# A change to a kernel

A Trainium2 kernel in raw Bass. Each change is traced through the code before it is run; then its result is given, and at the end why.

## The inputs

From the reference program:

~~~python
kernel_name = 'mk_recurrent_d1_jaxref_r4_e008f3'
_drawn_inputs = setup_inputs
def setup_inputs(seed: int=0):
    np.random.seed(seed)
    _w = jnp.asarray
    def _L0_attn_setup():
        import jax, jax.numpy as jnp
        import numpy as np
        D_MODEL = 256
        N_STATE = 256
        def _ssm_scan(A, B_x):
            a = jnp.broadcast_to(A, B_x.shape)
            def combine(c1, c2):
                a1, b1 = c1
                a2, b2 = c2
                return (a1 * a2, a2 * b1 + b2)
            _, h = jax.lax.associative_scan(combine, (a, B_x), axis=1)
            return h
        key = jax.random.key(seed)
        k_x, k_A, k_Bw, k_Bb, k_Cw, k_Cb = jax.random.split(key, 6)
        x = jax.random.normal(k_x, (8, 512, D_MODEL), dtype=jnp.float32)
        log_A = jax.random.normal(k_A, (N_STATE,), dtype=jnp.float32) * 0.1 - 1.0
        bnd_B = 1.0 / np.sqrt(D_MODEL)
        B_w = jax.random.uniform(k_Bw, (N_STATE, D_MODEL), minval=-bnd_B, maxval=bnd_B, dtype=jnp.float32)
        B_b = jax.random.uniform(k_Bb, (N_STATE,), minval=-bnd_B, maxval=bnd_B, dtype=jnp.float32)
        bnd_C = 1.0 / np.sqrt(N_STATE)
        C_w = jax.random.uniform(k_Cw, (D_MODEL, N_STATE), minval=-bnd_C, maxval=bnd_C, dtype=jnp.float32)
        C_b = jax.random.uniform(k_Cb, (D_MODEL,), minval=-bnd_C, maxval=bnd_C, dtype=jnp.float32)
        return {'x': x, 'log_A': log_A, 'B_w': B_w, 'B_b': B_b, 'C_w': C_w, 'C_b': C_b}
    _L0_attn_in = _L0_attn_setup()
    def _L0_ffn_setup():
        import jax, jax.numpy as jnp
        import numpy as np
        B, S, H, I, E, TOP_K = (1, 512, 256, 512, 8, 2)
        key = jax.random.key(seed)
        ks = jax.random.split(key, 6)
        x = jax.random.normal(ks[0], (B, S, H), dtype=jnp.float32)
        Wr = jax.random.normal(ks[1], (H, E), dtype=jnp.float32) * (1.0 / np.sqrt(H))
        br = jnp.zeros((E,), dtype=jnp.float32)
        W1 = jax.random.normal(ks[2], (E, H, I), dtype=jnp.float32) * (1.0 / np.sqrt(H))
        W3 = jax.random.normal(ks[3], (E, H, I), dtype=jnp.float32) * (1.0 / np.sqrt(H))
        W2 = jax.random.normal(ks[4], (E, I, H), dtype=jnp.float32) * (1.0 / np.sqrt(I))
        return {'x': x, 'Wr': Wr, 'br': br, 'W1': W1, 'W3': W3, 'W2': W2}
    _L0_ffn_in = _L0_ffn_setup()
    _d = {'L0_attn_x': _L0_attn_in['x'], 'L0_attn_log_A': _L0_attn_in['log_A'], 'L0_attn_B_w': _L0_attn_in['B_w'], 'L0_attn_B_b': _L0_attn_in['B_b'], 'L0_attn_C_w': _L0_attn_in['C_w'], 'L0_attn_C_b': _L0_attn_in['C_b'], 'L0_ffn_Wr': _L0_ffn_in['Wr'], 'L0_ffn_br': _L0_ffn_in['br'], 'L0_ffn_W1': _L0_ffn_in['W1'], 'L0_ffn_W3': _L0_ffn_in['W3'], 'L0_ffn_W2': _L0_ffn_in['W2']}
    _x0 = _d['L0_attn_x']
    _d['L0_attn_x'] = jax.random.normal(jax.random.fold_in(jax.random.key(seed), 1), (8, 1024, 256), dtype=_x0.dtype)
    del _x0
    return _d
def setup_inputs(seed=0):
    import zlib
    import numpy as np
    out = dict(_drawn_inputs(seed))
    spreads = {'L0_ffn_br': (0.0, 0.293)}
    factors = {'L0_attn_log_A': 64.0, 'L0_attn_B_b': 8.0, 'L0_attn_C_b': 6.491}
    for name, (base, spread) in spreads.items():
        noise = np.random.default_rng([zlib.crc32(name.encode()), seed]).standard_normal(out[name].shape)
        drawn = base * np.exp(spread * noise) if base else spread * noise
        out[name] = jnp.asarray(drawn.astype(out[name].dtype))
    for name, factor in factors.items():
        out[name] = (out[name] * factor).astype(out[name].dtype)
    return out
~~~

## The kernel

This version passes the check below. Parts that the changes do not touch are left out, as marked.

~~~python
from contextlib import ExitStack, contextmanager
import concourse.bass as bass
from concourse import mybir
P = 128
BATCH, SEQ, D = 8, 1024, 256
E, I = 8, 512
N_STATE = 256
EPS = 1e-5
T = BATCH * SEQ
TILES = T // P
CT = 4
CHUNKS = TILES // CT
CW = CT * P
KD = D // P
ROW = D + 2
KI = I // P
KN = N_STATE // P
TW = 2 * P
PAIR_TILES = 2 * T // TW
# ... lines 20 to 26 left out
W_COLS = 2 * KD * I + KI * D
W3_AT, W2_AT = KD * I, 2 * KD * I
W_PARTS = ((0, KD * I), (W3_AT, KD * I), (W2_AT, KI * D))
LO_AT = W2_AT
# ... lines 31 to 53 left out
def loop(eng, start, end, step):
    with eng.Fori(0, (end - start) // step) as n:
        yield n * step + start
def build(nc, x, log_A, B_w, B_b, C_w, C_b, Wr, br, W1, W3, W2, out):
    f32, f32r, bf16, i32 = mybir.dt.float32, mybir.dt.float32r, mybir.dt.bfloat16, mybir.dt.int32
    ALU, ACT, AX = mybir.AluOpType, mybir.ActivationFunctionType, mybir.AxisListType
    x_v = x.rearrange("b (j p) d -> p (b j) d", p=P)
    out_v = out.rearrange("b (j p) d -> p (b j) d", p=P)
    xn_rows = nc.dram_tensor("xn_rows", [T + TW, ROW], f32).ap()
    xn_v = xn_rows[0:T, 0:D].rearrange("(j p) d -> p j d", p=P)
    weights_v = xn_rows[0:T, D:ROW].rearrange("(j p) k -> p j k", p=P)
    y_rows = nc.dram_tensor("y_rows", [T + TW, D], f32).ap()
    y_v = y_rows[0:T, :].rearrange("(j p) d -> p j d", p=P)
    ctx = ExitStack()
    with ctx:
        def sb(name, shape, dt, where=ctx):
            return where.enter_context(nc.sbuf_tensor(name, shape, dt))
        def sem(name):
            return ctx.enter_context(nc.semaphore(name))
        x_kept = sb("x_kept", [P, LOADED_AGAIN[0] * CT, D], f32)
        h_sb = sb("h_sb", [P, BATCH * KN * SEQ], f32)
        ident = sb("ident", [P, P], f32)
        token_idx = sb("token_idx", [P, SLOT_TILES], i32)
        choice_of = sb("choice_of", [P, SLOT_TILES], f32)
        plan = sb("plan", [P, PLAN], i32)
        token_at = sb("token_at", [P, SLOT_TILES], i32)
        weights = sb("weights", [P, TILES, 2], f32)
        A_sb = sb("A_sb", [P, KN], f32)
        Bb_sb = sb("Bb_sb", [P, KN], f32)
        late_x = ExitStack()
        x_late = sb("x_late", [P, len(LOADED_AGAIN) * CT, D], f32, late_x)
        with ExitStack() as head:
            xnT = sb("xnT", [P, CHUNKS, KD, CW], f32, head)
            scratch = sb("scratch", [P, 2 * CT * D], f32, head)
            BwT = sb("BwT", [P, KD, N_STATE], f32, head)
            Wr_sb = sb("Wr_sb", [P, KD, E], f32, head)
            Wr_q = sb("Wr_q", [P, KD, Q], f32, head)
            stats = sb("stats", [P, 4, CT, 6], f32, head)
            meanvar = sb("meanvar", [P, CHUNKS, CT, 2], f32, head)
            rstd = sb("rstd", [P, CHUNKS, CT], f32, head)
            shift = sb("shift", [P, CHUNKS, CT], f32, head)
            br_sb = sb("br_sb", [P, E], f32, head)
            eps_sb = sb("eps_sb", [P, 1], f32, head)
            zero_bf = sb("zero_bf", [P, 2 * SLOT_TILES], bf16, head)
        with ExitStack() as mid:
# ... lines 99 to 109 stand in the diff
            ident_r = sb("ident_r", [P, P], f32r, mid)
        with ExitStack() as tail:
            pick = sb("pick", [P, P], f32r, tail)
            Cb_rows = sb("Cb_rows", [P, 2 * D], f32r, tail)
            Cb_raw = sb("Cb_raw", [P, D], f32, tail)
            Cw_raw = sb("Cw_raw", [P, KD, N_STATE], f32, tail)
            CwT = sb("CwT", [P, KN * D], f32, tail)
            pad_to_weights = sb("pad_to_weights", [P, W_COLS - 2 * KN * D - 3 * D - P], f32, tail)
            yy = sb("yy", [P, CHUNKS, CT * D], f32, tail)
        late_x.close()
        with ExitStack() as odd:
            odd_raw = sb("odd_raw", [P, W_COLS], f32, odd)
            odd_W = sb("odd_W", [P, 2 * W_COLS], f32r, odd)
            odd_xh = sb("odd_xh", [P, KD * P], f32r, odd)
            odd_xl = sb("odd_xl", [P, KD * P], f32r, odd)
            odd_h = sb("odd_h", [P, I], f32, odd)
            odd_hh = sb("odd_hh", [P, I], f32r, odd)
            odd_hl = sb("odd_hl", [P, I], f32r, odd)
            odd_y = sb("odd_y", [P, D], f32, odd)
            odd_y_low = sb("odd_y_low", [P, D], f32, odd)
            odd_xg = sb("odd_xg", [P, ROW], f32, odd)
        with ExitStack() as planning:
            odd_weights = sb("odd_weights", [P, 3 * W_COLS], f32, planning)
            plan_work = sb("plan_work", [P, 2 * KD * P + 3 * I], f32, planning)
        del pad_to_weights, odd_weights
        def x_of(c):
# ... lines 136 to 142 stand in the diff
            plan_cursor[0] += cols
            assert plan_cursor[0] <= plan_work.shape[1]
            return plan_work[:, at:at + cols]
        def xn_of(c):
            home = c - SECOND_USE + FIRST_USE if c >= SECOND_USE else c
            return h_sb[:, home * CT * D:(home + 1) * CT * D].rearrange("p (t d) -> p t d", t=CT)
        def wait_home(eng, c):
            if c == SECOND_USE:
                eng.wait_ge(xn_stored[FIRST_USE // 2], 32)
                eng.wait_ge(xnT_psum, FIRST_USE + CHUNKS - SECOND_USE)
        def wait_xn(eng, c):
            eng.wait_ge(xn_dve_ready, DVE_DONE[c])
            eng.wait_ge(xn_pool_ready, POOL_DONE[c])
            eng.wait_ge(xn_act_ready, ACT_DONE[c])
        zeros = xnT[:, 2, 0, 0:ROW]
        tab = [scratch[:, n * 512:(n + 1) * 512] for n in range(4)]
        cursor = [(BATCH - 1) * KN * SEQ]
        def late(cols, dt=f32):
            at = cursor[0]
            cursor[0] += cols
            assert cursor[0] <= BATCH * KN * SEQ
            v = h_sb[:, at:at + cols]
            return v if dt == f32 else v.bitcast(dt)
        Bw_raw = xnT[:, CHUNKS - 1, 0, :].rearrange("p (k d) -> p k d", k=KN)
        root, newton = xnT[:, CHUNKS - 1, 1, 0:TILES], xnT[:, CHUNKS - 1, 1, TILES:3 * TILES]
        before = late(P)
        ones = late(P)
        before_bf, ones_bf = late(P // 2, bf16), late(P // 2, bf16)
        iota_two = late(SLOT_TILES, bf16)
        iota_f = late(SLOT_TILES)
        token_val, edge_step = late(1), late(1)
        rank_desc = late(E)
        ENDS = PAIRS + 4
        slot_ends = tab[3][:, 2 * SLOT_TILES:2 * SLOT_TILES + ENDS]
        slot_ends_lo, slot_ends_hi = late(ENDS // 2, bf16), late(ENDS // 2, bf16)
        slot, edge = slot_ends[:, 0:PAIRS], slot_ends[:, PAIRS:ENDS]
        slot_lo, edge_lo = slot_ends_lo[:, 0:PAIRS], slot_ends_lo[:, PAIRS:ENDS]
        slot_hi, edge_hi = slot_ends_hi[:, 0:PAIRS], slot_ends_hi[:, PAIRS:ENDS]
        m1, m2 = late(TILES), late(TILES)
        key = tab[3][:, 512 - TILES:512]
        chosen = tab[3][:, 0:TILES * E // 2].bitcast(bf16)
        ends, starts, base = late(E), late(E), late(E)
        total_i = late(E, i32)
        logitsT = late(2 * CW)
        def one_hot_places(flat, tiles, cols):
            return flat[:, 0:tiles * 2 * cols].rearrange("p (n c k) -> p n c k", n=tiles, k=2)
# ... lines 189 to 209 left out
        bank = [ctx.enter_context(nc.psum_tensor(f"bank{n}", [P, 512], f32)) for n in range(8)]
# ... lines 211 to 213 left out
        ps_gate, ps_up, ps_xT, ps_y = (bank[0], bank[1]), (bank[2], bank[3]), bank[4], (bank[5], bank[7])
# ... lines 215 to 224 left out
        xn_dve_ready, xn_pool_ready, xn_act_ready = sem("xn_dve_ready"), sem("xn_pool_ready"), sem("xn_act_ready")
# ... lines 226 to 234 left out
        onehot_ready, onehot_used, table_psum, tables_ready = sem("onehot_ready"), sem("onehot_used"), sem("table_psum"), sem("tables_ready")
# ... lines 236 to 243 left out
        ident_r_ready = sem("ident_r_ready")
# ... lines 245 to 248 left out
        xT_psum, xh_ready, xl_ready = sem("xT_psum"), sem("xh_ready"), sem("xl_ready")
        gate_psum, up_psum, silu_ready, h_ready = sem("gate_psum"), sem("up_psum"), sem("silu_ready"), sem("h_ready")
        hh_ready, hl_ready = sem("hh_ready"), sem("hl_ready")
# ... lines 252 to 266 left out
        def w_part(n, low, of=W_sb):
            at, cols = W_PARTS[n]
            if n == 2:
                return of[:, 2 * at:2 * (at + cols)].rearrange("p (k s d) -> p k s d", k=KI, s=2)[:, :, low, :]
            return of[:, low * LO_AT + at:low * LO_AT + at + cols]
        def raw_part(n, of=raw):
            at, cols = W_PARTS[n]
            return of[:, at:at + cols].rearrange("p (k d) -> p k d", k=KI) if n == 2 else of[:, at:at + cols]
        W_v = (W1.rearrange("e (k p) i -> p e k i", p=P), W3.rearrange("e (k p) i -> p e k i", p=P),
               W2.rearrange("e (k p) d -> p e k d", p=P))
        def load_w(eng, n, e, to=raw):
            at, cols = W_PARTS[n]
            k = W_v[n].shape[2]
            source = W_v[n][:, e, :, :] if isinstance(e, int) else W_v[n][:, bass.ds(e, 1), :, :].rearrange("p e k i -> p (e k) i")
            return eng.dma_start(to[:, at:at + cols].rearrange("p (k i) -> p k i", k=k), source)
# ... lines 282 to 285 left out
        def _(eng):
# ... lines 287 to 297 left out
            def zero_rows():
# ... lines 299 to 302 left out
                for rows in (xn_rows, y_rows):
                    cols = rows.shape[1]
                    eng.dma_start(rows[T:T + TW, :].rearrange("(t p) d -> p t d", p=P),
                                  zeros[:, 0:cols].unsqueeze(1).broadcast_to([P, 2, cols])).then_inc(rows_zeroed, 16)
# ... lines 307 to 323 left out
            for n, (at, cols, b) in enumerate(LAST_PARTS):
                t, j = slice(at // D, (at + cols) // D), (CHUNKS - 1) * CT + at // D
                eng.wait_ge(out_ready, 2 * CHUNKS - 1 + n)
                eng.dma_start(out_v[:, j:j + cols // D, :], x_of(CHUNKS - 1)[:, t, :]).then_inc(out_stored, 16)
            eng.wait_ge(out_stored, 16 * (CHUNKS - 1 + len(LAST_PARTS)))
        @block.gpsimd
        def _(eng):
# ... lines 331 to 357 left out
            for c in range(CHUNKS):
                wait_apart(eng, rstd_ready, LN_GROUP[c] + 1)
                wait_home(eng, c)
                for t in POOL_TILES[c]:
                    last = eng.tensor_scalar(xn_of(c)[:, t, :], x_of(c)[:, t, :], meanvar[:, c, t, 0:1], rstd[:, c, t:t + 1],
                                             ALU.subtract, ALU.mult)
# ... lines 364 to 372 left out
            eng.tensor_tensor(w2, w2, w1, ALU.subtract).then_inc(weights_ready, 1)
            eng.wait_ge(pairs_ready, 1)
            def count(out, numbers, limits):
                n = numbers.shape[1]
                each = compared[:, 0:n * E].rearrange("p (n e) -> p n e", e=E)
                link(eng.tensor_tensor(each, numbers.unsqueeze(2).broadcast_to([P, n, E]),
                                       limits.unsqueeze(1).broadcast_to([P, n, E]), ALU.subtract))
# ... lines 380 to 395 left out
            def switches_of(a, b):
                now, just_now = switches[:, a + 1:b + 1], switches[:, a:b]
                switched = plan_f[:, SWITCH_AT + a:SWITCH_AT + b]
                link(eng.tensor_tensor(switched, now, just_now, ALU.subtract))
# ... lines 400 to 404 left out
            link(eng.tensor_tensor(pair_starts, pair_ends, pairs, ALU.subtract))
# ... lines 406 to 431 left out
            eng.tensor_tensor(token_step, token_step, trash, ALU.subtract).then_inc(token_step_ready, 1)
# ... lines 433 to 446 left out
            def odd_experts():
                link(eng.tensor_tensor(odds_before, odd_ends, odd_of, ALU.subtract))
# ... lines 449 to 456 left out
                link(eng.tensor_tensor(same, place.unsqueeze(2).broadcast_to([P, E, E]), place_of.unsqueeze(1).broadcast_to([P, E, E]), ALU.subtract))
# ... lines 458 to 489 left out
            def add_rows(rows, y):
                return eng.indirect_dma_start(out=y_rows, out_offset=rows, in_=y, in_offset=None, bounds_check=T + TW - 1, oob_is_err=True,
# ... lines 492 to 534 left out
        def _(eng):
# ... lines 536 to 540 left out
            def keep_xnT(c):
                eng.wait_ge(xnT_psum, c + 1)
                for k in range(KD):
                    last = eng.activation(xnT[:, c, k, :], bank[c % 2 * 2 + k][:, :], ACT.Copy)
                last.then_inc(xnT_ready, 1)
            def keep_logits(g):
# ... lines 547 to 549 left out
                eng.activation(logitsT[:, g % 2 * CW:(g % 2 + 1) * CW], ps_logitsT[:, :], ACT.Copy).then_inc(logitsT_ready, 1)
# ... lines 551 to 569 left out
            eng.activation(BwT[:, :, :], bank[5][:, :].rearrange("p (k n) -> p k n", k=KD), ACT.Copy).then_inc(BwT_ready, 1)
            eng.wait_ge(small_loaded, 64)
            eng.activation(Wr_q[:, :, 0:E], Wr_sb[:, :, :], ACT.Copy).then_inc(Wr_ready, 1)
# ... lines 573 to 597 left out
            keep_logits(CHUNKS // 4 - 1)
            for m in range(KN):
                keep_bx(BX_EARLY - 1, m)
            for pos in range(BX_EARLY, BX_BEFORE):
                if pos == BX_EARLY + 1:
                    eng.wait_ge(top2_ready, 2)
                    eng.activation(weights[:, :, 1], m2, ACT.Exp).then_inc(ratio_ready, 1)
                if pos == BX_EARLY + 2:
                    eng.activation(A_sb[:, :], A_sb[:, :], ACT.Sigmoid).then_inc(A_ready, 1)
                    eng.activation(shift[:, 0, 0:1], eps_sb[:, :], ACT.Silu)
                    eng.wait_ge(weights_ready, 1)
                    eng.dma_start(weights_v, weights[:, :, :], allow_slow_non_contiguous=True).then_inc(w_stored, 16)
                for m in range(KN):
                    keep_bx(pos, m)
            for pos in range(BX_BEFORE, BX_AFTER):
                for m in range(KN):
                    keep_bx(pos, m)
            def high(n):
                eng.activation(w_part(n, 0), raw_part(n), ACT.Copy).then_inc(w_high[n], 1)
            def switch_at(i):
                if isinstance(i, int) and i == XG_RING:
                    eng.wait_ge(plan_ready, 6)
                return planned(eng, SWITCH_AT + i, E - 1)
            def load_next(n, switch):
                e = planned(eng, PAIR_EXPERT_AT + switch, E - 1)
                wait_apart(eng, w_low[n], switch)
                load_w(eng, n, e).then_inc(raw_loaded[n], 16)
            def high_if(switch, n):
                with eng.If(switch > 0):
                    eng.wait_ge(raw_loaded[n], switch * 16 + 16)
                    high(n)
                    for m in ((), (0, 1), (2,))[n]:
                        load_next(m, switch + 1)
            eng.wait_ge(xn_dve_ready, DVE_DONE[CHUNKS - 1])
            eng.wait_ge(xn_pool_ready, POOL_DONE[CHUNKS - 1])
            eng.activation(ident_r[:, :], ident[:, :], ACT.Copy).then_inc(ident_r_ready, 1)
            eng.wait_ge(table_psum, 1)
            for n in range(3):
                eng.wait_ge(raw_loaded[n], 16)
                high(n)
            eng.wait_ge(tables_ready, 1)
            eng.wait_ge(choice_ready, 1)
            eng.wait_ge(plan_ready, 4)
            for pos in range(BX_AFTER, CHUNKS - 1):
                for m in range(KN):
                    keep_bx(pos, m)
# ... lines 644 to 650 stand in the diff
                eng.wait_ge(gate_psum, 2 * i + (n + 1))
                eng.activation(hbuf[:, n * 512:(n + 1) * 512], ps_gate[n][:, :], ACT.Silu).then_inc(silu_ready, 1)
            def h_high(i, r, n):
                eng.wait_ge(h_ready, 2 * i + (n + 1))
                eng.activation(hh[:, r, n * 512:(n + 1) * 512], hbuf[:, n * 512:(n + 1) * 512], ACT.Copy).then_inc(hh_ready, 1)
            def keep_y_low(i):
                eng.wait_ge(slot_weighed, i + 1)
                for t in range(2):
                    eng.activation(y_low[:, t, :], ps_y[t][:, D:2 * D], ACT.Identity, scale=w_slot[:, bass.ds(2 * i + t, 1)]).then_inc(y_low_ready, 1)
            def keep_C():
                eng.wait_ge(c_loaded, 48)
                eng.wait_ge(rows_cleared, 1)
                eng.activation(Cb_rows[CB_ROWS[1]:CB_ROWS[1] + 1, 0:D], Cb_raw[CB_ROWS[1]:CB_ROWS[1] + 1, :], ACT.Copy).then_inc(Cb_hi_ready, 1)
                for n in range(2):
                    eng.activation(Cb_rows[0:1, n * D:(n + 1) * D], Cb_raw[0:1, :], ACT.Copy).then_inc(Cb_ready, 1)
                eng.wait_ge(CwT_psum, 1)
                eng.activation(CwT[:, :], bank[6][:, :], ACT.Copy).then_inc(CwT_ready, 1)
            def odd_load(j):
                wait_apart(eng, odd_plan_ready, 1)
                if not isinstance(j, int) or j:
                    wait_apart(eng, odd_w_low, 3 * j)
                e = planned(eng, ODD_EXPERT_AT + j, E - 1)
                for n in range(3):
                    load_w(eng, n, e, odd_raw).then_inc(odd_raw_loaded, 16)
            def odd_high(j, n):
                eng.wait_ge(odd_raw_loaded, 48 * j + 48)
                eng.activation(w_part(n, 0, odd_W), raw_part(n, odd_raw), ACT.Copy).then_inc(odd_w_high, 1)
            def odd_piece(n, j):
                if n == 4:
                    eng.wait_ge(odd_xT_psum, j + 1)
                    eng.activation(odd_xh[:, :], ps_odd[:, 0:KD * P], ACT.Copy).then_inc(odd_xh_ready, 1)
                elif n in (5, 6):
                    eng.wait_ge(odd_up_psum, 2 * j + (n - 4))
                    eng.activation(odd_h[:, (n - 5) * D:(n - 4) * D], ps_odd[:, 0:D], ACT.Silu).then_inc(odd_silu_ready, 1)
                elif n == 7:
                    eng.wait_ge(odd_hT_psum, j + 1)
                    eng.activation(odd_hh[:, :], ps_odd[:, :], ACT.Copy).then_inc(odd_hh_ready, 1)
            def odd_keep_y_low(j):
                eng.wait_ge(odd_weighed, j + 1)
                eng.wait_ge(odd_done, j + 1)
                eng.activation(odd_y_low[:, :], ps_odd[:, D:2 * D], ACT.Identity, scale=w_slot[:, 2 * PAIR_TILES:2 * PAIR_TILES + 1]).then_inc(odd_y_low_ready, 1)
            def expert_step(i, n, y=True, gate=True, xT=True, odd=None, odd_ended=None):
                r = n % 2
                if y:
                    switch = switch_at(i)
                if xT:
                    switch_next = switch_at(i + 2)
                if y:
                    eng.wait_ge(tile_done, i)
                    keep_y_low(i - 1)
                    high_if(switch, 2)
                if odd_ended is not None:
                    odd_keep_y_low(odd_ended)
# ... lines 704 to 722 left out
            x_high(0, first_xh)
# ... lines 724 to 763 left out
        def _(eng):
# ... lines 765 to 804 left out
            def scale_one():
                while scaled[0] < can_scale[0] and not DVE_TILES[scaled[0]]:
                    scaled[0] += 1
                if scaled[0] < can_scale[0]:
                    c = scaled[0]
                    wait_home(eng, c)
                    for t in DVE_TILES[c]:
                        last = eng.tensor_scalar(xn_of(c)[:, t, :], x_of(c)[:, t, :], meanvar[:, c, t, 0:1], rstd[:, c, t:t + 1],
                                                 ALU.subtract, ALU.mult)
# ... lines 814 to 837 left out
            def top2(a, b):
# ... lines 839 to 849 left out
                eng.tensor_tensor(m2[:, at], m2[:, at], m1[:, at], ALU.subtract).then_inc(top2_ready, 1)
# ... lines 851 to 864 left out
            link(eng.tensor_tensor(T3, T0, counts, ALU.subtract))
# ... lines 866 to 870 left out
            link(eng.tensor_tensor(starts, ends, halves_of, ALU.subtract))
# ... lines 872 to 891 left out
            def one_hots(out, index, tiles, cols):
                iota = iota_two[:, 0:2 * cols].rearrange("p (c k) -> p c k", k=2).unsqueeze(1).broadcast_to([P, tiles, cols, 2])
                two = index.rearrange("p (n k) -> p n k", k=2).unsqueeze(2).broadcast_to([P, tiles, cols, 2])
# ... lines 895 to 899 left out
                def compare_hi():
                    one_hots(R_ring[r], slot_hi[:, at], BATCH_TILES, SLOT_TILES)
                link(one_hots(L_ring[r], slot_lo[:, at], BATCH_TILES, P), compare_hi)
                flat = L_ring[r].rearrange("p n c k -> p (n c k)")
                eng.tensor_scalar(flat, flat, token_val, None, ALU.mult).then_inc(onehot_ready, 1)
            def edge_tiles():
                one_hots(edge_R, edge_hi, 2, SLOT_TILES)
            link(one_hots(edge_L, edge_lo, 2, P), edge_tiles)
            last_edges = edge_L[:, 1, :, 1]
            eng.tensor_scalar(last_edges, last_edges, edge_step, None, ALU.mult).then_inc(edges_ready, 1)
            batch(0)
            eng.wait_ge(hist_psum, 1)
            eng.tensor_copy(hist, ps_hist[:, 0:SLOT_TILES]).then_inc(hist_ready, 1)
            batch(1)
            batch(2)
            eng.wait_ge(cum_psum, 1)
            link(eng.tensor_tensor_scan(t0, ones[:, 0:1].broadcast_to([P, SLOT_TILES]), ps_cum[:, SLOT_TILES:2 * SLOT_TILES], 0.0, ALU.mult, ALU.add))
            link(eng.tensor_tensor(t0, t0, ps_cum[:, SLOT_TILES:2 * SLOT_TILES], ALU.subtract))
            eng.tensor_tensor(cum, t0, ps_cum[:, 0:SLOT_TILES], ALU.add).then_inc(cum_ready, 1)
            for b in range(3, BATCHES):
                batch(b)
            eng.wait_ge(token_step_ready, 1)
            eng.wait_ge(table_psum, 1)
            first, second = ps_val[:, 0:SLOT_TILES], ps_val[:, SLOT_TILES:2 * SLOT_TILES]
            link(eng.tensor_copy(val, first))
            link(eng.tensor_tensor(val, val, second, ALU.add))
            link(eng.scalar_tensor_tensor(out=t0, in0=val, scalar=1.0, in1=token_step, op0=ALU.is_ge, op1=ALU.mult))
            link(eng.tensor_tensor(val, val, trash, ALU.add))
            eng.tensor_tensor(token_idx[:, :], t0, val, ALU.add).then_inc(tables_ready, 1)
            eng.tensor_scalar(choice_of[:, :], second, 1.0, None, ALU.is_ge).then_inc(choice_ready, 1)
            def low(n):
                eng.tensor_tensor(w_part(n, 1), raw_part(n), w_part(n, 0).bitcast(f32), ALU.subtract).then_inc(w_low[n], 1)
            def switch_at(i):
                if isinstance(i, int) and i == XG_RING:
                    eng.wait_ge(plan_ready, 6)
                return planned(eng, SWITCH_AT + i, E - 1)
            def low_if(switch, n):
                with eng.If(switch > 0):
                    eng.wait_ge(w_high[n], switch + 1)
                    low(n)
            def weigh(at, rows, column):
                return eng.scalar_tensor_tensor(out=w_slot[:, at], in0=rows[:, D + 1:D + 2], scalar=choice_of[:, bass.ds(column, 1)],
                                                in1=rows[:, D:D + 1], op0=ALU.mult, op1=ALU.add)
            def x_low(i, q, high=xh, low=xl):
                if isinstance(i, int) and i == XG_RING:
# ... lines 945 to 951 stand in the diff
            odd_slot = slice(2 * PAIR_TILES, 2 * PAIR_TILES + 1)
            def odd_low(j, n):
                eng.wait_ge(odd_w_high, 3 * j + (n + 1))
                eng.tensor_tensor(w_part(n, 1, odd_W), raw_part(n, odd_raw), w_part(n, 0, odd_W).bitcast(f32), ALU.subtract).then_inc(odd_w_low, 1)
            def odd_piece(n, j):
                if n == 4:
                    if isinstance(j, int):
                        eng.wait_ge(odd_plan_ready, 2)
                    column = planned(eng, COLUMN_AT + PAIR_TILES + j, SLOT_TILES - 1)
                    eng.wait_ge(odd_xh_ready, j + 1)
                    eng.tensor_tensor(odd_xl[:, :], ps_odd[:, 0:KD * P], odd_xh[:, :].bitcast(f32), ALU.subtract).then_inc(odd_xl_ready, 1)
                    weigh(odd_slot, odd_xg, column).then_inc(odd_weighed, 1)
                elif n in (5, 6):
                    half = odd_h[:, (n - 5) * D:(n - 4) * D]
                    eng.wait_ge(odd_silu_ready, 2 * j + (n - 4))
                    eng.tensor_tensor(half, half, ps_odd[:, D:2 * D], ALU.mult).then_inc(odd_h_ready, 1)
                elif n == 7:
                    eng.wait_ge(odd_hh_ready, j + 1)
                    eng.tensor_tensor(odd_hl[:, :], ps_odd[:, :], odd_hh[:, :].bitcast(f32), ALU.subtract).then_inc(odd_hl_ready, 1)
            def odd_add_y(j):
                eng.wait_ge(odd_y_low_ready, j + 1)
                if not isinstance(j, int) or j:
                    eng.wait_ge(odd_stored, 16 * j)
                eng.scalar_tensor_tensor(out=odd_y[:, :], in0=ps_odd[:, 0:D], scalar=w_slot[:, odd_slot], in1=odd_y_low[:, :], op0=ALU.mult,
                                         op1=ALU.add).then_inc(odd_y_ready, 1)
            def mul_up(i, n):
                eng.wait_ge(silu_ready, 2 * i + (n + 1))
                eng.wait_ge(up_psum, 2 * i + (n + 1))
                half = hbuf[:, n * 512:(n + 1) * 512]
                eng.tensor_tensor(half, half, ps_up[n][:, :], ALU.mult).then_inc(h_ready, 1)
            def h_low(i, r, n):
                cols = slice(n * 512, (n + 1) * 512)
                eng.wait_ge(hh_ready, 2 * i + (n + 1))
                eng.tensor_tensor(hl[:, r, cols], hbuf[:, cols], hh[:, r, cols].bitcast(f32), ALU.subtract).then_inc(hl_ready, 1)
            def add_y(i, r, stored):
                for t in range(2):
                    eng.wait_ge(y_low_ready, 2 * i + (t + 1))
                    if stored is not None and t == 0:
                        eng.wait_ge(y_stored[r], stored)
                    last = eng.scalar_tensor_tensor(out=y_sb[:, r, t, :], in0=ps_y[t][:, 0:D], scalar=w_slot[:, bass.ds(2 * i + t, 1)],
                                                    in1=y_low[:, t, :], op0=ALU.mult, op1=ALU.add)
                last.then_inc(y_ready, 1)
            def expert_step(i, n, stored=None, switched=True, w2=True, gate=True, xT=True, odd=None, odd_ended=None):
                r = n % 2
                if switched:
                    low_if(switch_at(i), 2)
                if w2:
                    add_y(i - 1, 1 - r, stored)
                if odd_ended is not None:
                    odd_add_y(odd_ended)
                if odd is not None:
                    odd_piece(n, odd)
                if not gate:
                    return
                if xT:
                    switch_next = switch_at(i + 2)
                mul_up(i + 1, 0)
                if xT:
                    low_if(switch_next, 0)
                mul_up(i + 1, 1)
                if xT:
                    x_low(i + 2, (n + 2) % XG_RING)
                h_low(i + 1, 1 - r, 0)
                if xT:
                    low_if(switch_next, 1)
                h_low(i + 1, 1 - r, 1)
                if odd is not None and n in (2, 3, 4):
                    odd_low(odd, n - 2)
            eng.wait_ge(first_asked, 1)
            for n in range(2):
                eng.wait_ge(w_high[n], 1)
                low(n)
            eng.wait_ge(choice_ready, 1)
            eng.wait_ge(plan_ready, 4)
            def count(out, numbers, limits, scratch):
                n, of = numbers.shape[1], limits.shape[1]
                each = scratch[:, 0:n * of].rearrange("p (n e) -> p n e", e=of)
                link(eng.tensor_tensor(each, numbers.unsqueeze(2).broadcast_to([P, n, of]), limits.unsqueeze(1).broadcast_to([P, n, of]), ALU.is_ge))
                eng.tensor_reduce(out, each, AX.X, ALU.add).then_inc(counts_ready, 1)
            switch = switch_at(0)
            for n in range(2):
                low_if(switch, n)
            x_low(0, 0, first_xh, first_xl)
# ... lines 1035 to 1040 left out
            low(2)
# ... lines 1042 to 1088 left out
            link(eng.tensor_tensor(Cb_rows[low_row, D:2 * D], Cb_raw[low_row, :], Cb_rows[low_row, 0:D].bitcast(f32), ALU.subtract))
            eng.tensor_tensor(Cb_rows[low_row, 0:D], Cb_raw[low_row, :], Cb_rows[low_row, 0:D].bitcast(f32), ALU.subtract).then_inc(Cb_ready, 1)
            expert_step(last, GROUP - 1, 16 * (last - 7) + in_ring(GROUP - 1), gate=False, xT=False)
            add_y(last, 1, 16 * (last - 7) + in_ring(GROUP))
            def apply(c, at, cols, b, done):
                two = yy[:, c, at:at + cols]
                eng.wait_ge(s_psum, done)
                eng.tensor_tensor(two, two, bank[b][:, 0:cols], ALU.mult).then_inc(u_ready, 1)
            def add_x(c, at, cols, done):
# ... lines 1098 to 1100 left out
                x_g = x_of(c).rearrange("p t d -> p (t d)")[:, at:at + cols]
                eng.tensor_tensor(x_g, yy[:, c, at:at + cols], x_g, ALU.add).then_inc(out_ready, 1)
# ... lines 1103 to 1111 left out
            for n, (at, cols, b) in enumerate(LAST_PARTS):
                apply(c, at, cols, b, 2 * c + 1 + n)
                if n == 0:
                    add_x(c - 1, 512, 512, 2 * c)
                add_x(c, at, cols, 2 * c + 1 + n)
        @block.tensor
        def _(eng):
            eng.wait_ge(consts_ready, 1)
            eng.wait_ge(bw_loaded, 16)
            for k in range(KD):
# ... lines 1122 to 1124 left out
            def transpose_xn(c):
# ... lines 1126 to 1128 left out
                for k in range(KD):
# ... lines 1130 to 1132 left out
            def router(g):
# ... lines 1134 to 1138 left out
                for k in range(KD):
                    for q in range(4):
                        last = eng.matmul(ps_logitsT[q * Q:(q + 1) * Q, :], Wr_q[:, k, :], xnT[:, 4 * g + q, k, :],
                                          start=k == 0, stop=k == KD - 1)
# ... lines 1143 to 1151 left out
            def bx_half(pos, m, between=lambda n: None, ks=range(KD)):
# ... lines 1153 to 1161 left out
                for k in ks:
                    last = eng.matmul(bank[b][:, :], BwT[:, k, m * P:(m + 1) * P], xnT[:, c, k, :], start=k == 0, stop=k == KD - 1)
                    if k == KD - 1:
                        last.then_inc(bx_psum, 1)
                    between(m * KD + k)
# ... lines 1167 to 1196 left out
            eng.wait_ge(slots_ready, 1)
            for g in range(4):
                last = eng.transpose(ps_edges[:, g * P:(g + 1) * P], tab[0][:, g * P:(g + 1) * P], ident[:, :])
            last.then_inc(edges_psum, 1)
            bx_half(BX_EARLY + 3, 1)
            make_bx(BX_EARLY + 4)
            eng.wait_ge(edges_ready, 1)
            for g in range(4):
                last = eng.matmul(ps_hist[:, 0:SLOT_TILES], edge_L[:, g // 2, :, g % 2], edge_R[:, g // 2, :, g % 2], start=g == 0, stop=g == 3)
            last.then_inc(hist_psum, 1)
            eng.matmul(ps_val[:, 0:2 * SLOT_TILES], zero_bf[:, 0:P], zero_bf[:, :], start=True, stop=False)
            def cumulate():
                eng.wait_ge(hist_ready, 1)
                eng.matmul(ps_cum[:, 0:SLOT_TILES], before, hist, start=True, stop=False)
                eng.matmul(ps_cum[:, 0:SLOT_TILES], ident[:, :], hist, start=False, stop=True)
                eng.matmul(ps_cum[:, SLOT_TILES:2 * SLOT_TILES], ones, hist, start=True, stop=True).then_inc(cum_psum, 1)
            def invert(b):
                eng.wait_ge(onehot_ready, b + 1)
                for n in range(BATCH_TILES):
                    for k in range(2):
                        last = eng.matmul(ps_val[:, k * SLOT_TILES:(k + 1) * SLOT_TILES], L_ring[b % OH_RING][:, n, :, k],
                                          R_ring[b % OH_RING][:, n, :, k], start=False, stop=False)
                last.then_inc(onehot_used, 1)
            for pos in range(BX_BEFORE, BX_AFTER):
                def some_batches(n):
                    at, of = (pos - BX_BEFORE) * KN * KD + n, (BX_AFTER - BX_BEFORE) * KN * KD
                    for b in range(at * BATCHES // of, (at + 1) * BATCHES // of):
                        invert(b)
                        if b == 0:
                            cumulate()
                make_bx(pos, between=some_batches)
            eng.matmul(ps_val[:, 0:2 * SLOT_TILES], zero_bf[:, 0:P], zero_bf[:, :], start=False, stop=True).then_inc(table_psum, 1)
            for pos in range(BX_AFTER, CHUNKS - 1):
                make_bx(pos)
            bx_half(CHUNKS - 1, 0)
            def transpose_x(r, loaded):
                eng.wait_ge(xg_loaded[r], loaded)
                for k in range(KD):
                    for t in range(2):
                        last = eng.transpose(ps_xT[:, k * TW + t * P:k * TW + (t + 1) * P].bitcast(f32r),
                                             xg[:, r, t, k * P:(k + 1) * P].bitcast(f32r), ident_r[:, :])
                last.then_inc(xT_psum, 1)
            def product(o, w_at, done, high_x=xh, low_x=xl):
                for m in range(KI):
                    part = o[m // 2][:, m % 2 * TW:(m % 2 + 1) * TW]
# ... lines 1242 to 1248 stand in the diff
                    if m % 2:
                        last.then_inc(done, 1)
            def gate(i):
                eng.wait_ge(silu_ready, 2 * i)
                eng.wait_ge(xl_ready, i + 1)
                product(ps_gate, 0, gate_psum)
            def up(i):
                eng.wait_ge(h_ready, 2 * i)
                eng.wait_ge(hl_ready, 2 * i)
                product(ps_up, W3_AT, up_psum)
            def down(i, r, first=False):
                eng.wait_ge(hl_ready, 2 * i + 2)
                if first:
                    eng.wait_ge(h_ready, 3)
                else:
                    eng.wait_ge(y_ready, i)
                for t in range(2):
                    for k in range(KI):
                        at = 2 * (W2_AT + k * D)
                        h_h, h_l = (h[:, r, k * TW + t * P:k * TW + (t + 1) * P] for h in (hh, hl))
                        eng.matmul(ps_y[t][:, :], h_h, W_sb[:, at:at + 2 * D], start=k == 0, stop=False)
                        last = eng.matmul(ps_y[t][:, 0:D], h_l, W_sb[:, at:at + D], start=False, stop=k == KI - 1)
                last.then_inc(tile_done, 1)
            def odd_transpose_x(j):
                eng.wait_ge(odd_xg_loaded, 16 * j + 16)
                if not isinstance(j, int) or j:
                    eng.wait_ge(odd_y_ready, j)
                for k in range(KD):
                    last = eng.transpose(ps_odd[:, k * P:(k + 1) * P].bitcast(f32r), odd_xg[:, k * P:(k + 1) * P].bitcast(f32r), ident_r[:, :])
                last.then_inc(odd_xT_psum, 1)
            def odd_gate_up(j, half):
                if half:
                    eng.wait_ge(odd_h_ready, 2 * j + 1)
                else:
                    eng.wait_ge(odd_xl_ready, j + 1)
                    eng.wait_ge(odd_w_low, 3 * j + 2)
                for n, w_at in enumerate((0, W3_AT)):
                    part = ps_odd[:, n * D:(n + 1) * D]
                    for k in range(KD):
                        at = w_at + k * I + half * D
                        x_h, x_l = odd_xh[:, k * P:(k + 1) * P], odd_xl[:, k * P:(k + 1) * P]
                        high, low = odd_W[:, at:at + D], odd_W[:, LO_AT + at:LO_AT + at + D]
                        eng.matmul(part, x_h, high, start=k == 0, stop=False)
                        eng.matmul(part, x_h, low, start=False, stop=False)
                        last = eng.matmul(part, x_l, high, start=False, stop=k == KD - 1)
                last.then_inc(odd_up_psum, 1)
            def odd_transpose_h(j):
                eng.wait_ge(odd_h_ready, 2 * j + 2)
                for k in range(KI):
                    last = eng.transpose(ps_odd[:, k * P:(k + 1) * P], odd_h[:, k * P:(k + 1) * P], ident[:, :])
                last.then_inc(odd_hT_psum, 1)
            def odd_down(j):
                eng.wait_ge(odd_hl_ready, j + 1)
                eng.wait_ge(odd_w_low, 3 * j + 3)
                for k in range(KI):
                    at = 2 * (W2_AT + k * D)
                    eng.matmul(ps_odd[:, :], odd_hh[:, k * P:(k + 1) * P], odd_W[:, at:at + 2 * D], start=k == 0, stop=False)
                    last = eng.matmul(ps_odd[:, 0:D], odd_hl[:, k * P:(k + 1) * P], odd_W[:, at:at + D], start=False, stop=k == KI - 1)
                last.then_inc(odd_done, 1)
            def odd_piece(n, j):
                if n == 3:
                    odd_transpose_x(j)
                elif n in (4, 5):
                    odd_gate_up(j, n - 4)
                elif n == 6:
                    odd_transpose_h(j)
                elif n == 7:
                    odd_down(j)
            def transpose_C():
                eng.wait_ge(c_loaded, 48)
                eng.wait_ge(odd_y_ready, ODD_TILES)
                for m in range(KN):
                    for k in range(KD):
# ... lines 1322 to 1327 left out
            eng.wait_ge(xl_ready, 1)
            product(ps_gate, 0, gate_psum, first_xh, first_xl)
            transpose_x(1, 32)
            eng.wait_ge(bx_ready, 2 * CHUNKS)
            product(ps_up, W3_AT, up_psum, first_xh, first_xl)
# ... lines 1333 to 1352 left out
            def states_out(c):
                h_g = h_half(c // 2 * 2, c % 2)
                last_chunk = c == CHUNKS - 1
                for n, (at, cols, b) in enumerate(LAST_PARTS if last_chunk else ((0, 2 * D, S_BANKS[c % 4][0]), (2 * D, 2 * D, S_BANKS[c % 4][1]))):
# ... lines 1357 to 1359 left out
                    eng.matmul(bank[b][:, 0:cols], pick[:, :], Cb_rows[:, 0:cols], start=True, stop=False)
                    for t in range(at // D, (at + cols) // D):
                        o = bank[b][:, t * D - at:(t + 1) * D - at]
                        for m in range(KN):
                            last = eng.matmul(o, h_g[:, m, t * P:(t + 1) * P], CwT[:, m * D:(m + 1) * D],
                                              start=False, stop=(t + 1) * D == at + cols and m == KN - 1)
# ... lines 1366 to 1391 left out
~~~

## The check

Each version is built for the chip and then run in the instruction-level simulator with its race detector on. The run must end, and the outputs must be finite and agree with the reference within bounds. A version can fail by a data race, a semaphore race, a deadlock, NaN or inf, wrong values, a read of memory that it has not written, or a refusal by the build. The simulator fills memory that was never written with NaN and refuses most reads of bytes that still belong to an earlier tile.

## Change 1, to the kernel above

~~~diff
--- before.py
+++ after.py
@@ -99,11 +99,8 @@
             raw = sb("raw", [P, W_COLS], f32, mid)
             W_sb = sb("W_sb", [P, 2 * W_COLS], f32r, mid)
             xg = sb("xg", [P, XG_RING, 2, ROW], f32, mid)
-            xh = sb("xh", [P, KD * TW], f32r, mid)
-            xl = sb("xl", [P, KD * TW], f32r, mid)
             hbuf = sb("hbuf", [P, KI * TW], f32, mid)
-            hh = sb("hh", [P, 2, KI * TW], f32r, mid)
-            hl = sb("hl", [P, 2, KI * TW], f32r, mid)
+            parts = sb("parts", [P, 5440], f32r, mid)
             y_sb = sb("y_sb", [P, Y_RING, 2, D], f32, mid)
             y_low = sb("y_low", [P, 2, D], f32, mid)
             w_slot = sb("w_slot", [P, SLOT_TILES], f32, mid)
@@ -136,7 +133,14 @@
             first = LOADED_AGAIN[0]
             x_c, at = (x_kept, c) if c < first else (x_late, c - first)
             return x_c[:, at * CT:(at + 1) * CT, :]
-        first_xh, first_xl = (odd_W[:, n * KD * TW:(n + 1) * KD * TW] for n in range(2))
+        X_STEP, H_STEP = 360, 1048
+        def x_part(at):
+            return parts[:, at:at + KD * X_STEP].rearrange("p (k n) -> p k n", k=KD)[:, :, 0:TW]
+        def h_part(at):
+            return parts[:, at:at + 2 * H_STEP].rearrange("p (r n) -> p r n", r=2)[:, :, 0:KI * TW]
+        xh, xl = x_part(16), x_part(656)
+        hh, hl = h_part(1272), h_part(3344)
+        first_xh, first_xl = (odd_W[:, n * KD * TW:(n + 1) * KD * TW].rearrange("p (k n) -> p k n", k=KD) for n in range(2))
         plan_cursor = [0]
         def plan_place(cols):
             at = plan_cursor[0]
@@ -644,7 +648,7 @@
             keep_bx(CHUNKS - 1, 0)
             def x_high(i, to=xh):
                 eng.wait_ge(xT_psum, i + 1)
-                eng.activation(to[:, :], ps_xT[:, :], ACT.Copy).then_inc(xh_ready, 1)
+                eng.activation(to, ps_xT[:, :].rearrange("p (k n) -> p k n", k=KD), ACT.Copy).then_inc(xh_ready, 1)
             def silu(i, n):
                 if not isinstance(i, int) or i:
                     eng.wait_ge(hl_ready, 2 * i + (n - 1))
@@ -945,7 +949,7 @@
                     eng.wait_ge(plan_ready, 6)
                 column = planned(eng, COLUMN_AT + i, SLOT_TILES - 2)
                 eng.wait_ge(xh_ready, i + 1)
-                eng.tensor_tensor(low[:, :], ps_xT[:, :], high[:, :].bitcast(f32), ALU.subtract).then_inc(xl_ready, 1)
+                eng.tensor_tensor(low, ps_xT[:, :].rearrange("p (k n) -> p k n", k=KD), high.bitcast(f32), ALU.subtract).then_inc(xl_ready, 1)
                 for t in range(2):
                     last = weigh(bass.ds(2 * i + t, 1), xg[:, q, t, :], column + t)
                 last.then_inc(slot_weighed, 1)
@@ -1242,7 +1246,7 @@
                     for k in range(KD):
                         at = w_at + k * I + m * P
                         high, low = W_sb[:, at:at + P], W_sb[:, LO_AT + at:LO_AT + at + P]
-                        x_h, x_l = high_x[:, k * TW:(k + 1) * TW], low_x[:, k * TW:(k + 1) * TW]
+                        x_h, x_l = high_x[:, k, :], low_x[:, k, :]
                         eng.matmul(part, high, x_h, start=k == 0, stop=False)
                         eng.matmul(part, low, x_h, start=False, stop=False)
                         last = eng.matmul(part, high, x_l, start=False, stop=k == KD - 1)
~~~

### Trace

1. The diff, in order.
   - Allocation: `xh`, `xl`, `hh`, `hl` become views of one f32r tensor `parts` of 5440 columns, placed after `hbuf`.
   - Views: `x_part` and `h_part` with steps 360 and 1048. `first_xh`/`first_xl` become three-dimensional views of `odd_W`.
   - `x_high` (ScalarE): reads `ps_xT`, writes `to`, increments `xh_ready`.
   - `x_low` (VectorE): subtraction into `low`, increments `xl_ready`.
   - `product` (TensorE): moving operands become `high_x[:, k, :]` and `low_x[:, k, :]`.

   No semaphore or PSUM bank changes.

2. Do the views inside `parts` overlap or leave it? KD = 2, TW = 256, KI*TW = 1024.
   - `xh` at 16 gives columns 16..272 and 376..632.
   - `xl` at 656 gives 656..912 and 1016..1272.
   - `hh` at 1272 gives 1272..2296 and 2320..3344.
   - `hl` at 3344 gives 3344..4368 and 4392..5416, and its full slice ends at 3344 + 2096 = 5440.

   All are disjoint and in bounds. The `x_part(656)` slice runs to 1376, but `[:, :, 0:TW]` cuts it at 1272. This closes.

3. Are the new operands legal and equal in content? `ps_xT[:, :]` has 512 columns, seen as (2, 256), matching `to`. `transpose_x` writes column `k * TW + t * P`, so half k of the PSUM holds k, and `high_x[:, k, :]` reads back the same 256 columns. Partitions stay in dim 0. Each VectorE subtraction still has at most one PSUM tensor input. `first_xh` splits a contiguous 512 columns into the same (k, n). Both `hh` and `hl` keep shape [P, 2, 1024], so `hh[:, r, a:b]` means the same. Values are right if the bytes are.

4. The `mid` scope is opened after `head` is closed, so its tensors lie over `head` bytes. The change moves every tensor from `hbuf` onward. Which head tensor now lies under each one? Byte offsets are taken from the common start.
   - Head: `xnT` is 16*2*512*4 = 65536. `scratch` runs to 73728 and `BwT` to 75776. `Wr_sb` (64) ends at 75840. `Wr_q` has Q = 32, since four groups fill 128 partitions of `ps_logitsT`, and ends at 76096. `stats` (384) ends at 76480 and `meanvar` (512) at 76992. `rstd` ends at 77248, `shift` at 77504, `br_sb` at 77536 and `eps_sb` at 77540. `zero_bf` has 2*SLOT_TILES bf16, that is 4S bytes, and covers 77540..77540+4S.
   - Ring sizes are on lines left out. `r = n % 2` indexes `y_sb`, which suggests Y_RING = 2. `(n + 2) % XG_RING` over a group of 8, together with the space budget, suggests XG_RING = 4.

5. Mid offsets before the change: `raw` to 12288, `W_sb` to 36864, `xg` to 45120, `xh` and `xl` to 49216, `hbuf` to 53312, `hh` and `hl` to 69696, `y_sb` to 73792, `y_low` to 75840, `w_slot` to 75840+4S. `ident_r` is 512 bytes after that. With S near 136 it covers about 76384..76896, which is `stats` and `meanvar`. That agrees with the two waits before its write, `xn_dve_ready` and `xn_pool_ready`: they cover the last readers of `meanvar`.

6. Mid offsets after: `hbuf` ends at 49216, `parts` (21760 bytes) at 70976, `y_sb` at 75072, `y_low` at 77120, `w_slot` at 77120+4S. `ident_r` covers 77120+4S..77632+4S. `zero_bf` ends at 77540+4S, so the last 420 bytes of `zero_bf` (all but the part below `ident_r`) fall under `ident_r`. S cancels in that figure, and padding of small tensors to 32 bytes moves it by only a few tens of bytes.

7. Who reads `zero_bf`, and when? TensorE reads it once before `cumulate`, with `start=True`, and again after the `BX_BEFORE..BX_AFTER` loop:
   `eng.matmul(ps_val[:, 0:2 * SLOT_TILES], zero_bf[:, 0:P], zero_bf[:, :], start=False, stop=True).then_inc(table_psum, 1)`.
   ScalarE writes `ident_r` thus:
   `eng.activation(ident_r[:, :], ident[:, :], ACT.Copy).then_inc(ident_r_ready, 1)`
   and only on the next line does `eng.wait_ge(table_psum, 1)`.
   So the wait that would show the closing matmul finished comes after the write.

8. Does something earlier order the pair? Before the write ScalarE has run `keep_bx(pos, m)` up to BX_AFTER - 1. Its waits are on left-out lines, and the natural one is `bx_psum`. For the last half, `last.then_inc(bx_psum, 1)` comes before `between(m * KD + k)`, which runs further `invert` batches, and the `zero_bf` matmul is issued after those. Completion of the bx matmul therefore says nothing about it. The two `xn_*_ready` waits concern VectorE and GpSimd scaling. The Trainium skill's overview page says engines run in parallel and meet only through semaphores. Nothing printed closes the pair.

9. Value effect: the closing matmul also adds the product of overwritten columns if ScalarE gets there first. Its stationary half `zero_bf[:, 0:P]` is the first 256 bytes, 77540..77796, below `ident_r` at about 77664 only partly, so nonzero products are possible. The unordered access comes first in any case.

10. Remaining places. `hbuf` now lies over chunks 11 and 12 of `xnT`, and `xh`/`xl` over 12 and 13. `hh[0]` covers 54304..58400, chunks 13 and 14. PE has issued bx for those chunks before the gate product, whose completion the silu waits on. `w_slot` and `y_low` are written only in the expert phase, after `plan_ready`, over LayerNorm small tensors long read. These look closed.

11. Space: `parts` adds 1280 bytes to mid, giving 77632+4S = 78176 for S = 136. Head already needs 77540+4S = 78084. The peak rises by about 92 bytes. The full total depends on left-out PLAN and cannot be formed exactly, so a refusal is possible but not shown.

12. Weighing: shapes, views and arithmetic hold. The fault is the shifted `ident_r` over `zero_bf`, written by ScalarE with no order against TensorE's closing `ps_val` matmul. It is unordered on every schedule, so a race report is expected first. What weakens the forecast is the inferred ring sizes.

Verdict before the run: it fails with a data race (chance of passing: 10 in 100).

### Result

The version failed with a data race.

~~~text
RaceCondition: Single-core race (core 0)
WRITE(ident_r) without proper synchronization with prior op READ(zero_bf) which is PE instruction #381, but this WRITE is only synchronized with PE instructions through #372.
Prior Instruction I-11036 :  PE Matmult out=[dt.float32@bank7_set:[[512, 128], [1, 272]]] in=[dt.bfloat16@zero_bf_set:[[272, 128], [1, 272]], dt.bfloat16@zero_bf_set:[[272, 128], [1, 128]]] start_tensor_calc=False stop_tensor_calc=True tile_size=(128, 128) tile_position=(0, 0)  update:S[table_psum]++1
Current Instruction I-2927 : ACT Activation wait:S[xn_pool_ready]>=15 out=[dt.float32r@ident_r_set:[[128, 128], [1, 128]]] in=[dt.float32@ident_set:[[128, 128], [1, 128]], 0, 1, 0] func=ActivationFunctionType.Copy  update:S[ident_r_ready]++1
~~~

## Trying a fix

Steps 6 to 8 found it: the WRITE(ident_r), I-2927, is synchronized with PE only through #372, while READ(zero_bf), I-11036, is #381 and raises `table_psum`. The repair must put ScalarE's existing `table_psum` wait ahead of that write; the layout can stay.

~~~diff
--- before.py
+++ after.py
@@ -635,6 +635,6 @@
             eng.wait_ge(xn_dve_ready, DVE_DONE[CHUNKS - 1])
             eng.wait_ge(xn_pool_ready, POOL_DONE[CHUNKS - 1])
+            eng.wait_ge(table_psum, 1)
             eng.activation(ident_r[:, :], ident[:, :], ACT.Copy).then_inc(ident_r_ready, 1)
-            eng.wait_ge(table_psum, 1)
             for n in range(3):
                 eng.wait_ge(raw_loaded[n], 16)
~~~

The closing matmul is the last printed reader of `zero_bf`, so waiting for its count orders the write. ScalarE met this wait one line later anyway, so only `ident_r_ready` comes later; a deadlock would need a left-out PE wait on it before the closing matmul, which is unlikely. The build passed. The remaining risk is a later overlap that the first race hid: the shifted `parts`, `y_sb` or `w_slot` over scratch used in left-out planning lines. Chance of passing: 85 in 100.

The patched version passed the check.

The run confirms that the reordered wait closes the reported race, that no deadlock follows and that no later overlap shows; nothing was run on a chip. The patch cures the fault and keeps the whole change. It gives up only the freedom of the `ident_r` copy to run ahead of the closing matmul. The deadlock forecast guessed at left-out lines, and a wait on `ident_r_ready` by another engine on that path would also have mattered. No other printed place needs mending. The forecast's list is off in one name: by the offsets of steps 4 and 6, `parts` and `y_sb` lie over the tensor `scratch`, and `w_slot` does not.

## Why change 1 failed

The deciding rule is from the Trainium skill's overview: engines run in parallel and only semaphores order them, so a write needs a wait that covers the last reader, on another engine, of the bytes it reuses. Before the change the two `xn_*_ready` waits were such a cover. A chip would be exposed: ones from the identity inside both `zero_bf` operands would add to `ps_val`, if the write came first (not run).

The trace in hindsight. The forecast was right, and steps 6 to 8 decided it. Step 10 is false in one detail: by the offsets of steps 4 and 6, `y_low` (75072 to 77120) also lies over the end of `BwT` and over the router weights, and the last 124 bytes of `w_slot` (77120 to 77664) lie over `zero_bf`, so not only over LayerNorm tensors. VectorE's `table_psum` wait covers the latter, and the verdict does not rest on it. The row of 272 elements settles S = 136; the ring sizes in step 4 were a guess that the result fits. Step 8 guessed the unprinted waits of `keep_bx`; the result is consistent with it. Step 11's space doubt is settled, since the kernel built and ran. The patched version keeps the same layout and passes, so the remaining overlaps raised no report. Step 9's wrong values remain not run.

To carry over. When a buffer in a stacked, reused scope changes its size or place, recompute its byte range and that of every tensor that moves with it. Then check that the writes to each are ordered after the last reads and writes of the older bytes it now lies over.
